# A change to a kernel

A Trainium2 kernel in Tile. Each change is traced through the code before it is run; then its result is given, and at the end why.

## The inputs

The reference program's inputs, by name, type and shape:

~~~text
x: float32 [2708, 512]
adj: float32 [2708, 2708]
L0_gnn_W: float32 [512, 512]
L0_gnn_b: float32 [512]
L2_gnn_W_sa: float32 [512, 512]
L2_gnn_a_sa: float32 [1, 1024]
L2_gnn_W_gcnb: float32 [512, 512]
L2_gnn_b_gcnb: float32 [512]
L2_gnn_Wa: float32 [1, 1024]
L2_gnn_ba: float32 [1]
L2_gnn_Wb: float32 [1, 1024]
L2_gnn_bb: float32 [1]
L3_gnn_weight: float32 [512, 512]
~~~

## The kernel

This version passes the check below. Parts that the changes do not touch are left out, as marked.

~~~python
from contextlib import ExitStack, contextmanager
import concourse.bass as bass
import concourse.tile as tile
from concourse import mybir
from concourse.masks import make_identity
from concourse._compat import with_exitstack
F32 = mybir.dt.float32
F32R = mybir.dt.float32r
BF16 = mybir.dt.bfloat16
F16 = mybir.dt.float16
I32 = mybir.dt.int32
AF = mybir.ActivationFunctionType
ALU = mybir.AluOpType
AX = mybir.AxisListType
PSUM = bass.MemoryType.PSUM
DRAM = bass.MemoryType.DRAM
P = 128
LN_EPS = 1e-5
HEAD_EPS = 1e-12
SUM_EPS = 1e-5
SLOPE = 0.01
MASKED = 1e30
WHOLE128 = 1.5 * 2.0**30
ROOM = (0, 9, 8, 7, 7, 6, 6, 6, 5, 5, 5, 5, 5, 4, 4, 4, 4, 4, 4, 4, 4, 1)
DIRECT = {1: (0, 1), 2: (0,), 3: (0,), 5: (0,), 8: (0,), 9: (0,),
          13: (0,), 14: (0,), 15: (0,), 16: (0,), 17: (0,)}
GROUPS = (
    (1,), (2, 3), (4, 5, 6), (7, 8, 9), (10, 11, 12), (13, 14, 15), (16, 17, 18), (19, 20), (21,),
)
WHOLE3 = 5
AHEAD3 = 5
FETCHES3 = 3
def over_partitions(row: bass.AP, n: int):
    return bass.AP(tensor=row.tensor, offset=row.offset, ap=[[0, P], [1, n]])
@with_exitstack
def dense_layers(
    ctx: ExitStack,
    tc: tile.TileContext,
    x: bass.AP,
    adj: bass.AP,
    adj_t: bass.AP,
    w0_t: bass.AP,
    b0: bass.AP,
    w_sa: bass.AP,
    a_sa: bass.AP,
    w_gcnb: bass.AP,
    b_gcnb: bass.AP,
    wa: bass.AP,
    ba: bass.AP,
    wb: bass.AP,
    bb: bass.AP,
    w3_t: bass.AP,
    out: bass.AP,
):
    nc = tc.nc
    N, D = x.shape
    KC = D // P
    NB = -(-N // P)
    W = 2 * P
    NG = -(-N // W)
    CH = 3
    NFULL = N // P
    AHEAD = 6
    PREP = 2
    def rows(b: int) -> int:
        return min(P, N - b * P)
    def width(g: int) -> int:
        return min(W, N - g * W)
    def blocks(g: int):
        return [b for b in (2 * g, 2 * g + 1) if b < NB]
    parts = [(j, min(CH, NFULL - j), P) for j in range(0, NFULL, CH)]
    if N % P:
        parts.append((NFULL, 1, N % P))
    NPART = len(parts)
    PER_LAYER = NG * NPART
    const = ctx.enter_context(tc.tile_pool(name="const", bufs=1))
    feat = ctx.enter_context(tc.tile_pool(name="feat", bufs=1))
    fa_ctx = ctx.enter_context(ExitStack())
    stream = ctx.enter_context(tc.tile_pool(name="stream", bufs=AHEAD + 1))
    work = ctx.enter_context(tc.tile_pool(name="work", bufs=2))
    small = ctx.enter_context(tc.tile_pool(name="small", bufs=4))
    ps_mm = ctx.enter_context(tc.tile_pool(name="ps_mm", bufs=6, space=PSUM))
    ps_sm = ctx.enter_context(tc.tile_pool(name="ps_sm", bufs=2, space=PSUM))
    fb = [feat.tile([P, D], F32, tag=f"fb{b}", name=f"fb{b}") for b in range(NB)]
    fc = [feat.tile([P, D], F32, tag=f"fc{b}", name=f"fc{b}") for b in range(NB)]
    fa_pool = fa_ctx.enter_context(tc.tile_pool(name="feat_a", bufs=1))
    fa = [fa_pool.tile([P, D], F32, tag=f"fa{b}", name=f"fa{b}") for b in range(NB)]
    ident = const.tile([P, P], F32, name="ident")
    make_identity(nc, ident)
    ident_b = const.tile([P, P], BF16, name="ident_b")
    nc.vector.tensor_copy(ident_b, ident)
    ones = const.tile([P, 1], F32, name="ones")
    nc.vector.memset(ones, 1.0)
    half = const.tile([P, NB], F32, name="half")
    nc.vector.memset(half, 0.5)
    neg_half = const.tile([P, 1], F32, name="neg_half")
    nc.vector.memset(neg_half, -0.5)
    b0_row = const.tile([P, D], F32, name="b0_row")
    nc.scalar.dma_start(b0_row, over_partitions(b0, D))
    bg_row = const.tile([P, D], F32, name="bg_row")
    nc.scalar.dma_start(bg_row, over_partitions(b_gcnb, D))
    ba_col = const.tile([P, 1], F32, name="ba_col")
    nc.scalar.dma_start(ba_col, over_partitions(ba, 1))
    bb_col = const.tile([P, 1], F32, name="bb_col")
    nc.scalar.dma_start(bb_col, over_partitions(bb, 1))
    row_sum = const.tile([P, NB], F32, name="row_sum")
    row_cnt = const.tile([P, NB], F32, name="row_cnt")
    dinv = const.tile([P, NB], F32, name="dinv")
    head = const.tile([P, NB], F32, name="head")
    rdeg = const.tile([P, NB], F32, name="rdeg")
    nc.vector.memset(row_sum, 1.0)
    nc.vector.memset(row_cnt, 1.0)
    cols = const.tile([P, NB, 6], F32, name="cols")
# ... lines 114 to 116 left out
    def load_until(k: int):
        while issued[0] <= min(k, 4 * PER_LAYER - 1):
# ... lines 119 to 122 left out
            t = stream.tile([P, CH, W], F32, tag="adj", name=f"adj{i}")
# ... lines 124 to 131 left out
    def run_layer(layer: int, products, prep, finish):
# ... lines 133 to 135 left out
        for k in range(PER_LAYER):
            for q in range(k, min(k + PREP, PER_LAYER - 1) + 1):
                if q not in ready:
                    load_until(base + q + (AHEAD - PREP))
                    ready[q] = prep(*divmod(q, NPART), chunk_of.pop(base + q))
            g, part = divmod(k, NPART)
            operands = ready.pop(k)
            if part == 0:
                acc = {
                    b: [ps_mm.tile([P, D], F32, tag="mm", name=f"l{layer}_{n}_{b}") for n in products]
# ... lines 146 to 164 left out
    def transposed(pool, src, b: int, dt, eye, name: str):
        m = rows(b)
        ps = ps_sm.tile([P, KC, P], dt, tag="sm", name=f"{name}p{b}")
        for k in range(KC):
            nc.tensor.transpose(ps[:, k, :m], src[:m, k * P : (k + 1) * P], eye[:m, :m])
        t = pool.tile([P, KC, P], dt, tag=name, name=f"{name}{b}", bufs=2)
        nc.scalar.copy(t[:, :, :m], ps[:, :, :m])
        return t
    def project(xt, b: int, weight, name: str):
        m = rows(b)
        ps = ps_mm.tile([P, D], F32, tag="mm", name=f"{name}{b}")
        for k in range(KC):
            nc.tensor.matmul(
                ps[:m, :], xt[:, k, :m], weight[:, k, :], start=(k == 0), stop=(k == KC - 1)
            )
        return ps
    def as_row(dst, src, name: str):
        for b0_ in range(0, NB, KC):
            ps = ps_sm.tile([P, KC * P], F32, tag="sm", name=f"{name}{b0_}")
            n = 0
            for b in range(b0_, min(b0_ + KC, NB)):
                m = rows(b)
                nc.tensor.transpose(
                    ps[:, n : n + m], src(b)[:m].to_broadcast([m, P]), ident[:m, :m]
                )
                n += m
            nc.scalar.copy(dst[:, b0_ * P : b0_ * P + n], ps[:, :n])
    def layernorm(dst, t, m: int, name: str):
        st = small.tile([P, 6], F32, tag="st", name=f"st_{name}")
        nc.vector.bn_stats(st[:m], t[:m])
        mv = small.tile([P, 2], F32, tag="mv", name=f"mv_{name}")
        nc.vector.bn_aggr(mv[:m], st[:m])
        rs = small.tile([P, 1], F32, tag="rs", name=f"rs_{name}")
        nc.vector.tensor_scalar(rs[:m], mv[:m, 1:2], LN_EPS, None, op0=ALU.add)
        nc.gpsimd.tensor_tensor(rs[:m], rs[:m], neg_half[:m], op=ALU.pow)
        nc.vector.tensor_scalar(
            dst[:m], t[:m], mv[:m, 0:1], rs[:m], op0=ALU.subtract, op1=ALU.mult
        )
    def weights(dst, src):
        nc.scalar.dma_start(dst, src.rearrange("(k p) o -> p k o", p=P))
    with tc.tile_pool(name="pre0", bufs=1) as pre:
        w0 = pre.tile([P, KC, D], F32, name="w0")
        weights(w0, w0_t)
        for b in range(NB):
            m = rows(b)
            nc.scalar.dma_start(fb[b][:m], x[b * P : b * P + m, :])
            ar = pre.tile([P, N], F32, tag="arow", name=f"arow{b}", bufs=2)
# ... lines 212 to 230 left out
    def finish0(b, ps):
        m = rows(b)
        t = work.tile([P, D], F32, tag="t", name=f"t0_{b}")
        nc.vector.tensor_tensor(t[:m], ps[:m], fc[b][:m], op=ALU.add)
        nc.vector.scalar_tensor_tensor(
            t[:m], t[:m], dinv[:m, b : b + 1], fb[b][:m], op0=ALU.mult, op1=ALU.add
        )
        layernorm(fa[b], t, m, f"0_{b}")
    run_layer(0, ["y"], lambda g, part, a: [[(a, fc)]], finish0)
    with tc.tile_pool(name="l1", bufs=1) as l1:
        head_row = l1.tile([P, N], F32, name="head_row")
        as_row(head_row, lambda b: head[:, b : b + 1], "head_")
        def prep1(g, part, a):
            j0, nj, r = parts[part]
            w = width(g)
            inc = l1.tile([P, CH, W], F32, tag="inc", name=f"inc{g}_{part}", bufs=PREP + 2)
            row = head_row[:r, None, g * W : g * W + w].to_broadcast([r, nj, w])
            av = a[:r, :nj, :w]
            nc.vector.scalar_tensor_tensor(
                inc[:r, :nj, :w], av, 0.0, row, op0=ALU.is_gt, op1=ALU.mult
            )
            nc.vector.tensor_tensor(inc[:r, :nj, :w], inc[:r, :nj, :w], av, op=ALU.add)
            return [[(inc, fa)]]
        def finish1(b, ps):
            m = rows(b)
            t = work.tile([P, D], F32, tag="t", name=f"t1_{b}")
            nc.vector.scalar_tensor_tensor(
                t[:m], ps[:m], rdeg[:m, b : b + 1], fa[b][:m], op0=ALU.mult, op1=ALU.add
            )
            layernorm(fb[b], t, m, f"1_{b}")
        run_layer(1, ["e"], prep1, finish1)
    with tc.tile_pool(name="l2", bufs=1) as l2:
        sl_row = l2.tile([P, N], F32, name="sl_row")
        with tc.tile_pool(name="pre2", bufs=1) as pre:
            wsa = pre.tile([P, KC, D], F32, name="wsa")
            weights(wsa, w_sa)
            wg = pre.tile([P, KC, D], F32, name="wg")
            weights(wg, w_gcnb)
            a_rows = pre.tile([P, 2 * D], F32, name="a_rows")
            nc.scalar.dma_start(a_rows, over_partitions(a_sa, 2 * D))
            vrows = pre.tile([4 * KC, P], F32, name="vrows")
            nc.scalar.dma_start(vrows[: 2 * KC], wa.rearrange("o (c q) -> (o c) q", q=P))
            nc.scalar.dma_start(vrows[2 * KC :], wb.rearrange("o (c q) -> (o c) q", q=P))
            vec = pre.tile([P, 6, KC], F32, name="vec")
            pv = ps_sm.tile([P, KC * P], F32, tag="sm", name="pv")
            nc.tensor.transpose(pv[:, : 4 * KC], vrows, ident[: 4 * KC, : 4 * KC])
            nc.vector.tensor_copy(vec[:, 0:4, :].rearrange("p t k -> p (t k)"), pv[:, : 4 * KC])
            for s in range(2):
                for k in range(KC):
                    scr = work.tile([P, D], F32, tag="t", name=f"scr{s}_{k}")
# ... lines 281 to 284 left out
            for b in range(NB):
# ... lines 286 to 289 left out
                pc = ps_sm.tile([P, KC * P], F32, tag="sm", name=f"pc{b}")
# ... lines 291 to 300 left out
        with tc.tile_pool(name="main2", bufs=2) as main:
            sums = {}
            def prep2(g, part, a):
# ... lines 304 to 306 left out
                if part == 0:
                    sums[g] = [
                        main.tile([P, W], F32, tag=f"sum_{n}", name=f"sum_{n}{g}") for n in "eab"
                    ]
                se, sa, sb = sums[g]
                z = main.tile([P, CH, W], F32, tag="z", name=f"z{g}_{part}", bufs=2)
# ... lines 313 to 319 left out
                e = main.tile([P, CH, W], F32, tag="e", name=f"e{g}_{part}", bufs=PREP + 2)
# ... lines 321 to 339 left out
            def finish2(b, p_b, p_a):
                m = rows(b)
                g, ib = divmod(b, 2)
                pc = ps_sm.tile([P, KC * P], F32, tag="sm", name=f"ps2_{b}")
# ... lines 344 to 347 left out
                att = small.tile([P, 4], F32, tag="att", name=f"att{b}")
# ... lines 349 to 355 left out
                t = work.tile([P, D], F32, tag="t", name=f"t2_{b}")
# ... lines 357 to 368 left out
    l3 = ctx.enter_context(tc.tile_pool(name="l3", bufs=1))
    xw = [l3.tile([P, D], F32R, tag=f"xw{b}", name=f"xw{b}") for b in range(NB)]
    with tc.tile_pool(name="pre3", bufs=1) as pre:
        bw = pre.tile([P, KC, D], BF16, name="bw")
        for k in range(KC):
            w3 = pre.tile([P, D], F32, tag="w3", name=f"w3_{k}")
            nc.scalar.dma_start(w3, w3_t[k * P : (k + 1) * P, :])
            neg = pre.tile([P, D], F32, tag="neg", name=f"neg{k}")
# ... lines 377 to 380 left out
        for b in range(NB):
            m = rows(b)
            bx = pre.tile([P, D], BF16, tag="bx", name=f"bx{b}", bufs=2)
# ... lines 384 to 387 left out
    def prep3(g, part, a):
        j0, nj, r = parts[part]
        w = width(g)
        av = a[:r, :nj, :w]
        hi = l3.tile([P, CH, W], F32R, tag="hi", name=f"hi{g}_{part}", bufs=PREP + 2)
        lo = l3.tile([P, CH, W], F32R, tag="lo", name=f"lo{g}_{part}", bufs=PREP + 2)
        nc.scalar.copy(hi[:r, :nj, :w], av)
        nc.vector.tensor_tensor(
            lo[:r, :nj, :w], av, hi[:r, :nj, :w].bitcast(F32), op=ALU.subtract
        )
        return [[(lo, xw), (hi, xw)]]
    def finish3(b, ps):
        m = rows(b)
        t = work.tile([P, D], F32, tag="t", name=f"t3_{b}")
        nc.vector.scalar_tensor_tensor(
            t[:m], ps[:m], 0.0, fb[b][:m], op0=ALU.max, op1=ALU.add
        )
        o = work.tile([P, D], F32, tag="o", name=f"o{b}")
        layernorm(o, t, m, f"3_{b}")
        nc.scalar.dma_start(out[b * P : b * P + m, :], o[:m])
    run_layer(3, ["o"], prep3, finish3)
@with_exitstack
def sparse_layers(ctx, tc, x, adj, adj_t, w0_t, b0, w_sa, a_sa, w_gcnb, b_gcnb, wa, ba, wb, bb, w3_t,
                  out, over):
    nc = tc.nc
    N, D = x.shape
    KC = D // P
    NB = -(-N // P)
    PAD = N
    FW = D + 4
    def rows(b: int) -> int:
        return min(P, N - b * P)
    def direct(b: int):
        return tuple(range(NB)) if b == 0 else DIRECT.get(b, ())
    def tiles(b: int) -> int:
        return len(direct(b)) + ROOM[b]
    const = ctx.enter_context(tc.tile_pool(name="s_const", bufs=1))
    feat = ctx.enter_context(tc.tile_pool(name="s_feat", bufs=1))
    small = ctx.enter_context(tc.tile_pool(name="s_small", bufs=4))
    dram = ctx.enter_context(tc.tile_pool(name="s_dram", bufs=1, space=DRAM))
    f = [feat.tile([P, FW], F32, tag=f"f{b}", name=f"f{b}") for b in range(NB)]
    f0_other = feat.tile([P, FW], F32, tag="f0_other", name="f0_other")
    first = [f[0], f0_other]
    packed = [feat.tile([P, NB, P], F32, tag="a0", name="a0")] + [
        feat.tile([P, tiles(b), rows(b)], F32, tag=f"a{b}", name=f"a{b}") for b in range(1, NB)
    ]
    index_of = {
        g[0]: const.tile([P, sum(ROOM[b] for b in g)], I32, tag=f"i{g[0]}", name=f"i{g[0]}")
# ... lines 436 to 441 left out
    y_rows = dram.tile([PAD + P, D], F32, tag="y_rows", name="y_rows")
    x1_rows = dram.tile([PAD + P, D], F32, tag="x1_rows", name="x1_rows")
    x2_rows = dram.tile([PAD + P, FW], F32, tag="x2_rows", name="x2_rows")
    xw_rows = dram.tile([PAD + P, D], F16, tag="xw_rows", name="xw_rows")
    ident = const.tile([P, P], F32, name="s_ident")
    make_identity(nc, ident)
    ones = const.tile([P, 1], F32, name="s_ones")
    nc.vector.memset(ones, 1.0)
    ones_b = const.tile([P, 1], BF16, name="s_ones_b")
    nc.vector.memset(ones_b, 1.0)
    neg_half = const.tile([P, 1], F32, name="s_neg_half")
    nc.vector.memset(neg_half, -0.5)
    row_sum = const.tile([P, NB], F32, name="s_row_sum")
    nc.vector.memset(row_sum, 1.0)
    dinv = const.tile([P, NB], F32, name="s_dinv")
    rdeg = const.tile([P, NB], F32, name="s_rdeg")
    found = const.tile([P, NB], F32, name="s_found")
    nc.vector.memset(found, 0.0)
    dia = const.tile([P, NB], F32, name="s_dia")
    dia_own = const.tile([P, NB], F32, name="s_dia_own")
    nc.vector.memset(dia_own, 0.0)
    dia_pos = const.tile([P, NB], F32, name="s_dia_pos")
    own0 = const.tile([P, NB], F32, name="s_own0")
    own1 = const.tile([P, NB], F32, name="s_own1")
    head0_row = const.tile([P, P], F32, name="s_head0_row")
    vl_row = const.tile([P, D], F32, name="s_vl_row")
    for t in (*f, f0_other):
        nc.vector.memset(t[:, D + 1 :], 0.0)
    def own_by_itself(b: int) -> bool:
        return b not in direct(b)
    def gathered(pool, dst_w: int, src, b: int, i: int, dtype=F32):
        t = pool.tile([P, FW if dst_w > D else D], dtype, tag="xg", name=f"xg{b}_{i}")
        nc.gpsimd.indirect_dma_start(
            out=t[:, :dst_w], out_offset=None, in_=src[:, :],
            in_offset=bass.IndirectOffsetOnAxis(ap=index[b][:, i : i + 1], axis=0),
        )
        return t
    @contextmanager
    def in_order():
# ... lines 481 to 485 left out
        for i in traced[start:]:
            if i.engine in ahead:
                tc.add_manual_dep(
# ... lines 489 to 495 left out
    def rsqrt_of(dst, v, m: int, n: int, name: str):
        r = small.tile([P, 2, 4], F32, tag="rsqs", name=f"rsqs_{name}")
        r0, r1 = r[:m, 0, :n], r[:m, 1, :n]
        nc.scalar.activation(r0, v, AF.Sqrt)
        newton(dst, v, r0, r1, n)
    def newton(dst, v, r0, r1, n: int):
        nc.vector.reciprocal(r0, r0)
        if n == 1:
            nc.vector.scalar_tensor_tensor(r1, r0, v, r0, op0=ALU.mult, op1=ALU.mult)
        else:
            nc.vector.tensor_tensor(r1, r0, v, op=ALU.mult)
            nc.vector.tensor_tensor(r1, r1, r0, op=ALU.mult)
        nc.vector.tensor_scalar(r1, r1, -0.5, 1.5, op0=ALU.mult, op1=ALU.add)
        nc.vector.tensor_tensor(dst, r0, r1, op=ALU.mult)
    def layernorm(dst, t, m: int, name: str, on_pool: bool = False, on_act: bool = False):
        st = small.tile([P, 6], F32, tag="st", name=f"st_{name}")
        nc.vector.bn_stats(st[:m], t[:m])
        mv = small.tile([P, 2], F32, tag="mv", name=f"mv_{name}")
        nc.vector.bn_aggr(mv[:m], st[:m])
        rs = small.tile([P, 2], F32, tag="rs", name=f"rs_{name}")
# ... lines 516 to 531 left out
    ps_mm = l01_ps.enter_context(tc.tile_pool(name="s_ps_mm", bufs=2, reuse_waits="tile", space=PSUM))
    l0_ps = ctx.enter_context(ExitStack())
    ps_t = l0_ps.enter_context(
        tc.tile_pool(name="s_ps_t", bufs=1, side="right", reuse_waits="tile", space=PSUM)
    )
    ps_s = l0_ps.enter_context(
        tc.tile_pool(name="s_ps_s", bufs=1, side="right", reuse_waits="tile", space=PSUM)
    )
    l01 = ctx.enter_context(ExitStack())
    heads = l01.enter_context(tc.tile_pool(name="s_heads", bufs=1, reuse_waits="tile"))
    head_row = heads.tile([P, N], F32, name="s_head_row")
    with tc.tile_pool(name="s_pre", bufs=1) as pre:
        TM = max(ROOM)
        TS = max(sum(ROOM[b] for b in g) for g in GROUPS)
        GM = max(len(g) for g in GROUPS)
        NT = NB + 3
        CUT = (NB // 2) * P
        arows = {}
        row_sums = pre.tile([P, NB, 2], F32, name="s_row_sums")
        def place_of_x(b: int):
            return f[b] if b else first[1]
        def load(b: int):
            m = rows(b)
            arows[b] = []
            for c0, c1 in ((0, CUT), (CUT, N)):
                ar = pre.tile([P, CUT], F32, tag="arow", name=f"arow{b}_{c0}", bufs=4)
                nc.sync.dma_start(ar[:m, : c1 - c0], adj[b * P : b * P + m, c0:c1])
                arows[b].append(ar[:m, : c1 - c0])
        def load_x(b: int):
            m = rows(b)
            nc.sync.dma_start(place_of_x(b)[:m, :D], x[b * P : b * P + m, :])
            nc.sync.dma_start(packed[0][:m, b, :], adj_t[b * P : b * P + m, 0:P])
# ... lines 564 to 567 left out
        w0 = pre.tile([P, KC, D], F32, name="s_w0")
        nc.scalar.dma_start(w0, w0_t.rearrange("(k p) o -> p k o", p=P))
        zero = pre.tile([P, D], F32, tag="y", name="s_zero", bufs=3)[:, :P]
# ... lines 571 to 577 left out
        masked = pre.tile([P, FW - D], F32, name="s_masked")
# ... lines 579 to 582 left out
        tri = pre.tile([P, P], F32, name="s_tri")
# ... lines 584 to 588 left out
        step = pre.tile([P, P], BF16, name="s_step")
# ... lines 590 to 593 left out
        off_dia = pre.tile([P, P], BF16, name="s_off_dia")
        nc.vector.tensor_scalar(off_dia, ident, 0.0, None, op0=ALU.is_equal)
        slot = pre.tile([P, TM * P], mybir.dt.int16, name="s_slot")
        nc.gpsimd.iota(slot, pattern=[[1, TM * P]], base=0, channel_multiplier=0)
        turn_i = pre.tile([P, TM], I32, name="s_turn_i")
        nc.gpsimd.iota(turn_i, pattern=[[P, TM]], base=1, channel_multiplier=1)
        order = pre.tile([P, TM], F32, name="s_order")
        nc.vector.tensor_copy(order, turn_i)
        start_i = pre.tile([P, NB], I32, name="s_start_i")
        nc.gpsimd.iota(start_i, pattern=[[P, NB]], base=-PAD, channel_multiplier=0)
        start = pre.tile([P, NB], F32, name="s_start")
        nc.vector.tensor_copy(start, start_i)
        lane_i = pre.tile([P, GM], I32, name="s_lane_i")
        nc.gpsimd.iota(lane_i, pattern=[[0, GM]], base=0, channel_multiplier=1)
        lane = pre.tile([P, GM], BF16, name="s_lane")
        nc.vector.tensor_copy(lane, lane_i)
        keep = pre.tile([P, GM, NB], BF16, name="s_keep")
        nc.vector.memset(keep, 1.0)
        nc.vector.memset(keep[:, :, 0:1], 0.0)
        def sum_rows(b: int):
            m = rows(b)
            for h, ar in enumerate(arows[b]):
                unused = pre.tile([P, CUT], mybir.dt.uint8, tag="unused", name=f"unused{b}_{h}", bufs=1)
                nc.scalar.activation(
                    unused[:m, : ar.shape[1]], ar, AF.Copy, accum_out=row_sums[:m, b, h : h + 1]
                )
        def degree(b: int):
            m = rows(b)
            deg = small.tile([P, 1], F32, tag="deg", name=f"deg{b}")
            nc.vector.scalar_tensor_tensor(
                deg[:m], row_sums[:m, b, 0:1], 1.0, row_sums[:m, b, 1:2], op0=ALU.add, op1=ALU.add
            )
            degree_of[b] = deg
        degree_of = {}
        def root(b: int):
            m = rows(b)
            deg = degree_of[b]
            root_ = small.tile([P, 2], F32, tag="root", name=f"root{b}")
            nc.scalar.activation(root_[:m, 0:1], deg[:m], AF.Sqrt)
            degree_of[b] = (deg, root_)
        def inverse_root(b: int):
            m = rows(b)
            deg, root_ = degree_of.pop(b)
            newton(dinv[:m, b : b + 1], deg[:m], root_[:m, 0:1], root_[:m, 1:2], 1)
        search = {}
        group_of = {b: g for g in GROUPS for b in g}
        def mark(b: int):
# ... lines 641 to 643 left out
            if i == 0:
                find = ps_s.tile([P, D], F32, tag="find", name=f"find{b}", bufs=2)
# ... lines 646 to 651 left out
            mask = pre.tile([P, NB * P], BF16, tag="mask", name=f"mask{b}", bufs=2)
            nc.vector.memset(mask[:, N:], 0.0)
            for ar, c0 in zip(arows[b], (0, CUT)):
# ... lines 655 to 658 left out
                if own_by_itself(b) and 0 <= own < ar.shape[1]:
# ... lines 660 to 663 left out
                    scr = small.tile([P, P], F32, tag="dia", name=f"dia{b}", bufs=1)
# ... lines 665 to 675 left out
        def own_diagonal(b: int):
            if own_by_itself(b):
                g, m = group_of[b], rows(b)
                nc.vector.scalar_tensor_tensor(
                    dia_own[:m, b : b + 1], search[g]["hits"][:m, g.index(b), b : b + 1], 0.0,
                    dia[:m, b : b + 1], op0=ALU.is_equal, op1=ALU.mult,
                )
        def count(g):
            b0_, G = g[0], len(g)
            hit = small.tile([P, GM, NB], BF16, tag="hit", name=f"hit{b0_}")
            nc.vector.tensor_scalar(hit[:, :G], search[g]["hits"], 0.0, None, op0=ALU.is_gt)
            turn = small.tile([P, GM, NB], F32, tag="turn", name=f"turn{b0_}")
# ... lines 688 to 693 left out
            table = small.tile([P, GM, NT], BF16, tag="table", name=f"table{b0_}")
# ... lines 695 to 697 left out
        def count_partitions(g):
            b0_, G = g[0], len(g)
            nc.tensor.matmul(
                search[g]["before"], tri, found[:, b0_ : b0_ + G], start=True, stop=True
            )
        def steps_of(g):
            b0_, G = g[0], len(g)
            table, diff = search[g]["table"], search[g]["diff"]
            base = small.tile([P, 2, GM], F32, tag="base", name=f"base{b0_}")
            nc.vector.tensor_copy(base[:, 0, :G], search[g]["before"])
# ... lines 708 to 718 left out
        def look_up(g):
            b0_, G = g[0], len(g)
            base, diff = search[g]["base"], search[g]["diff"]
            steps = small.tile([P, GM, NT], BF16, tag="steps", name=f"steps{b0_}")
            nc.scalar.copy(steps[:, :G], diff.rearrange("p (g c) -> p g c", g=G))
            looked = ps_s.tile([P, D], F32, tag="looked", name=f"looked{b0_}", bufs=1)
            T = sum(ROOM[b] for b in g)
            lv = looked[:, : T * NT].rearrange("p (t c) -> p t c", t=T)
            after = pre.tile([P, TS * P], BF16, tag="after", name=f"after{b0_}", bufs=1)
# ... lines 728 to 740 left out
        def keep_looked(g):
            T = sum(ROOM[b] for b in g)
            look = pre.tile([P, TS, NT], F32, tag="look", name=f"look{g[0]}", bufs=2)
            nc.scalar.copy(look[:, :T], search[g]["looked"])
            search[g]["look"] = look
        def list_nodes(g):
            b0_ = g[0]
            T = sum(ROOM[b] for b in g)
            look = search.pop(g)["look"]
            own = small.tile([P, TS], F32, tag="turns", name=f"turns{b0_}")
            at = 0
# ... lines 752 to 770 left out
            row_at = small.tile([P, TS], I32, tag="row_at", name=f"row_at{b0_}")
# ... lines 772 to 785 left out
        def fetch(n: int):
            for b, t, row in to_fetch[:n]:
                nc.gpsimd.indirect_dma_start(
                    out=packed[b][:, t + len(direct(b)), :], out_offset=None, in_=adj_t,
                    in_offset=bass.IndirectOffsetOnAxis(ap=row, axis=0), element_offset=b * P,
                )
            del to_fetch[:n]
        sum0 = ps_mm.tile([P, D], F32, tag="sum0", name="l0_0", bufs=1)
        summed = []
        x_t, y_of = {}, {}
        def transpose_x(b: int):
            m = rows(b)
            xr = place_of_x(b)
            pt = ps_t.tile([P, KC, P], F32, tag="t", name=f"pt0_{b}")
            for k in range(KC):
                nc.tensor.transpose(pt[:, k, :m], xr[:m, k * P : (k + 1) * P], ident[:m, :m])
            x_t[b] = pt
        def keep_transposed(b: int):
            m = rows(b)
            pt = x_t[b]
            xt = pre.tile([P, KC, P], F32, tag="xt", name=f"xt0_{b}", bufs=2)
            nc.scalar.copy(xt[:, :, :m], pt[:, :, :m])
            x_t[b] = xt
        def project0(b: int):
            m = rows(b)
            xt = x_t.pop(b)
            ps = ps_mm.tile([P, D], F32, tag="mm", name=f"y{b}")
            for k in range(KC):
                nc.tensor.matmul(
                    ps[:m], xt[:, k, :m], w0[:, k, :], start=(k == 0), stop=(k == KC - 1)
                )
            y_of[b] = ps
        def scale0(b: int):
            m = rows(b)
            ps = y_of[b]
            y = f[0] if b == 0 else pre.tile([P, D], F32, tag="y", name=f"yt{b}", bufs=3)
            nc.scalar.activation(y[:m, :D], ps[:m], AF.Copy, scale=dinv[:m, b : b + 1])
            nc.scalar.dma_start(y_rows[b * P : b * P + m, :], y[:m, :D])
            y_of[b] = y
        def fold(b: int):
            m = rows(b)
            y, xr = y_of[b], place_of_x(b)
            nc.vector.scalar_tensor_tensor(
                own0[:m, b : b + 1], dia_own[:m, b : b + 1], 1.0, dinv[:m, b : b + 1],
                op0=ALU.add, op1=ALU.mult,
            )
            nc.vector.tensor_tensor(xr[:m, :D], xr[:m, :D], b0_row[:m], op=ALU.add)
            nc.vector.scalar_tensor_tensor(
                xr[:m, :D], y[:m, :D], own0[:m, b : b + 1], xr[:m, :D], op0=ALU.mult, op1=ALU.add
            )
        def grow0(b: int):
            y, m = y_of.pop(b), rows(b)
            nc.tensor.matmul(
                sum0, packed[0][:m, b, :], y[:m, :D], start=(not summed),
                stop=(len(summed) == NB - 1),
            )
            summed.append(b)
        def add_row_sums(g):
            b0_, n, m = g[0], len(g), rows(g[0])
            nc.vector.tensor_tensor(
                row_sum[:m, b0_ : b0_ + n], row_sums[:m, b0_ : b0_ + n, 0],
                row_sums[:m, b0_ : b0_ + n, 1], op=ALU.add,
            )
        counts_of = {}
        def count_positive(g, pool):
            b0_, G, m = g[0], len(g), rows(g[0])
            hr = ps_s.tile([P, D], F32, tag="find", name=f"hr{b0_}", bufs=2)
# ... lines 853 to 858 left out
            for k, b in enumerate(g):
                n, nd = tiles(b), len(direct(b))
                valid = small.tile([P, TM], BF16, tag="valid", name=f"valid{b}")
                nc.vector.tensor_scalar(valid[:, : ROOM[b]], index[b], PAD, None, op0=ALU.is_lt)
                pos = pool.tile([P, max(ROOM) + 2, P], BF16, tag="pos", name=f"pos{b}", bufs=1)
# ... lines 864 to 870 left out
        def head_steps(g):
            b0_, G, m = g[0], len(g), rows(g[0])
            at = slice(b0_, b0_ + G)
            hd = small.tile([P, 3, GM], F32, tag="hd", name=f"hd{b0_}")
            h0, h1, cv = (hd[:m, c, :G] for c in range(3))
            r = small.tile([P, 2, GM], F32, tag="root", name=f"root_h{b0_}")
            r0, r1 = r[:m, 0, :G], r[:m, 1, :G]
            def counts():
                add_row_sums(g)
                if g == (0,):
                    nc.vector.tensor_tensor(cv, counts0[:, 0:1], counts0[:, 1:2], op=ALU.add)
                else:
                    nc.vector.tensor_tensor(
                        cv, counts_of[g][:m, D - GM : D - GM + G], dia_pos[:m, at], op=ALU.add
                    )
                nc.vector.tensor_scalar(h1, cv, HEAD_EPS**2, None, op0=ALU.max)
            def roots():
                nc.scalar.activation(r0, h1, AF.Sqrt)
            def shares():
                newton(h0, h1, r0, r1, G)
                nc.vector.tensor_tensor(h1, cv, h0, op=ALU.mult)
                nc.vector.tensor_tensor(h1, h1, row_sum[:m, at], op=ALU.add)
                nc.vector.reciprocal(rdeg[:m, at], h1)
                if g == (0,):
                    counts_of[g] = ps_s.tile([P, D], F32, tag="find", name="hr0", bufs=2)
                    return
                nc.vector.tensor_tensor(own1[:m, at], h0, dia_pos[:m, at], op=ALU.mult)
                nc.vector.tensor_tensor(own1[:m, at], own1[:m, at], dia_own[:m, at], op=ALU.add)
                nc.vector.tensor_tensor(own1[:m, at], own1[:m, at], rdeg[:m, at], op=ALU.mult)
                nc.vector.tensor_scalar(own1[:m, at], own1[:m, at], 1.0, None, op0=ALU.add)
            def spread():
                hr = counts_of[g]
                for k in range(G):
                    nc.tensor.transpose(
                        hr[:, k * m : (k + 1) * m], hd[:m, 0, k : k + 1].to_broadcast([m, P]),
                        ident[:m, :m],
                    )
            def keep_heads():
                hr = counts_of.pop(g)
                dst = head0_row if g == (0,) else head_row[:, b0_ * P : b0_ * P + G * m]
                nc.scalar.copy(dst, hr[:, : G * m])
            return [counts, roots, shares, spread, keep_heads]
        counts0 = small.tile([P, 2], F32, tag="counts", name="counts0", bufs=1)
        def count_block0():
            for h, ar in enumerate(arows.pop(0)):
                nc.vector.tensor_scalar(
                    ar, ar, 0.0, 0.0, op0=ALU.is_gt, op1=ALU.add, accum_out=counts0[:, h : h + 1]
                )
        last_at = {g: arrival.index(g[-1]) for g in GROUPS}
        NTURN = len(arrival)
        def came(at: int):
            return arrival[at] if 0 <= at < NTURN else None
        def each(action, at: int):
            if 0 <= at < NTURN:
                action(arrival[at])
        def turn(at: int):
            step_of = {at - last_at[g]: g for g in GROUPS}
            def chain(action, since: int):
                if since in step_of:
                    action(step_of[since])
# ... lines 931 to 957 left out
        room = pre.tile([1, NB], F32, name="s_room")
        for b in range(NB):
            nc.vector.memset(room[:, b : b + 1], float(P * ROOM[b]))
        tot = ps_s.tile([P, D], F32, tag="find", name="tot", bufs=2)
        nc.tensor.matmul(tot[0:1, :NB], ones, found, start=True, stop=True)
        n_over = pre.tile([1, 1], F32, name="s_n_over")
# ... lines 964 to 966 left out
    work = ctx.enter_context(tc.tile_pool(name="s_work", bufs=2, side="right", reuse_waits="tile"))
    w2 = ctx.enter_context(ExitStack())
    wp = w2.enter_context(tc.tile_pool(name="s_w2", bufs=1, side="right", reuse_waits="tile"))
    wsa = wp.tile([P, KC, D], F32, name="s_wsa")
    bw = wp.tile([P, KC, D], BF16, name="s_bw")
    vr_row = wp.tile([P, D], F32, name="s_vr_row")
    sequence = [0, 1, NB - 1, *range(2, NB - 1)]
    def features(b: int, i: int, old0):
        j = direct(b)[i]
        return f[j] if j else old0
    sum1 = ps_mm.tile([P, D], F32, tag="sum1", name="l1_0", bufs=1)
    with tc.tile_pool(name="s_l0", bufs=10, reuse_waits="tile") as lp:
        a_row = lp.tile([P, 2, D], F32, tag="a_row", name="s_a_row", bufs=1)
        vec = lp.tile([P, 2, KC], F32, tag="vec", name="s_vec", bufs=1)
        def attention_loads():
            nc.scalar.dma_start(wsa, w_sa.rearrange("(k p) o -> p k o", p=P))
            for s in range(2):
                nc.scalar.dma_start(
                    a_row[:, s, :], over_partitions(a_sa[0, s * D : (s + 1) * D], D)
                )
        def attention_columns(s: int):
            for k in range(KC):
                scr = lp.tile([P, D], F32, tag="scr", name=f"scr{s}_{k}", bufs=1)
                nc.vector.scalar_tensor_tensor(
                    scr, wsa[:, k, :], 1.0, a_row[:, s, :], op0=ALU.mult, op1=ALU.mult,
                    accum_out=vec[:, s, k : k + 1],
                )
        def attention_rows():
            for s, row in enumerate((vl_row, vr_row)):
                pv = ps_t.tile([P, KC, P], F32, tag="t", name=f"pv{s}")
                for k in range(KC):
                    nc.tensor.transpose(
                        pv[:, k, :], vec[:, s, k : k + 1].to_broadcast([P, P]), ident
                    )
                nc.scalar.copy(row.rearrange("p (k i) -> p k i", i=P), pv)
        def signs(k: int):
            w3 = work.tile([P, D], F32, tag="xb", name=f"s_w3_{k}")
            nc.scalar.dma_start(w3, w3_t[k * P : (k + 1) * P, :])
            neg = lp.tile([P, D], F32, tag="scr", name=f"s_neg{k}", bufs=1)
            nc.vector.tensor_scalar(neg, w3, 0.0, None, op0=ALU.is_lt)
            nc.vector.scalar_tensor_tensor(
                bw[:, k, :], w3, 0.0, neg, op0=ALU.is_gt, op1=ALU.subtract
            )
        nc.vector.memset(own1[:, 0:1], 1.0)
        grown1 = []
        def grow1(j: int):
            r = rows(j)
            inc = lp.tile([P, P], F32, tag="inc0", name=f"inc0_{j}", bufs=2)
# ... lines 1015 to 1030 left out
        def several(*actions):
            def act():
                for a in actions:
                    a()
            return act
# ... lines 1036 to 1045 left out
        for at, b in enumerate(sequence):
            m = rows(b)
            if b:
# ... lines 1049 to 1052 left out
                for i, j in enumerate(direct(b)):
                    if j == b:
                        own = lp.tile([P, D], F32, tag="own", name=f"y_own{b}", bufs=1)
# ... lines 1056 to 1060 left out
                ps = ps_mm.tile([P, D], F32, tag="mm", name=f"l0_{b}")
# ... lines 1062 to 1070 left out
            t = work.tile([P, D], F32, tag="t", name=f"t0_{b}")
# ... lines 1072 to 1082 left out
    wp2 = w2.enter_context(tc.tile_pool(name="s_w22", bufs=1, side="right", reuse_waits="tile"))
    vrows = wp2.tile([2 * KC, P], F32, name="s_vrows")
    nc.scalar.dma_start(vrows[:KC], wa[0, :D].rearrange("(c q) -> c q", q=P))
    nc.scalar.dma_start(vrows[KC:], wb[0, :D].rearrange("(c q) -> c q", q=P))
    bab = wp2.tile([P, 2], F32, name="s_bab")
    nc.scalar.dma_start(bab[:, 0:1], over_partitions(ba, 1))
    nc.scalar.dma_start(bab[:, 1:2], over_partitions(bb, 1))
    own_row = wp2.tile([P, 2, D], F32, name="s_own_row")
    nc.scalar.dma_start(own_row[:, 0, :], over_partitions(wa[0, D:], D))
    nc.scalar.dma_start(own_row[:, 1, :], over_partitions(wb[0, D:], D))
    bg_row = wp2.tile([P, D], F32, name="s_bg_row")
    nc.scalar.dma_start(bg_row, over_partitions(b_gcnb, D))
    wg = wp2.tile([P, KC, D], F32, name="s_wg")
    nc.scalar.dma_start(wg, w_gcnb.rearrange("(k p) o -> p k o", p=P))
    wab = wp2.tile([P, 2, KC], F32, name="s_wab")
    l2_ps = ctx.enter_context(ExitStack())
    ps_acc = l2_ps.enter_context(
        tc.tile_pool(name="s_ps_acc", bufs=2, side="right", reuse_waits="tile", space=PSUM)
    )
    state = {}
    def old_new(b: int):
        return (f[b], f[b]) if b else (first[0], first[1])
    def open_block(b: int, pool, ps_pool, tag: str):
        m = rows(b)
        old, _ = old_new(b)
        own = small.tile([P, 5], F32, tag="own", name=f"own{b}")
        for c, row in enumerate((vl_row, own_row[:, 0, :], own_row[:, 1, :])):
            scr = work.tile([P, D], F32, tag="xb", name=f"scr2_{b}_{c}")
# ... lines 1111 to 1115 left out
        slp = ps_pool.tile([P, KC * P], F32, tag=tag, name=f"slp{b}")
        nc.tensor.transpose(slp[:, :m], own[:m, 0:1].to_broadcast([m, P]), ident[:m, :m])
        sl = pool.tile([P, P], F32, tag="sl", name=f"sl{b}")
        nc.vector.tensor_copy(sl[:, :m], slp[:, :m])
        esum = pool.tile([P, P], F32, tag="esum", name=f"esum{b}")
        state[b] = {"own": own, "sl": sl, "esum": esum, "src": {}, "ae": {}, "parts": []}
    def weights_of(ev, av, sl, a, scores, name: str):
        n = len(scores)
        for i, score in enumerate(scores):
            nc.scalar.activation(ev[:, i, :], sl, AF.Identity, bias=score)
        nc.vector.scalar_tensor_tensor(ev, ev, SLOPE, ev, op0=ALU.mult, op1=ALU.max)
        nc.vector.tensor_scalar(av, a, 0.0, MASKED, op0=ALU.is_equal, op1=ALU.mult)
        nc.vector.tensor_tensor(ev, ev, av, op=ALU.add)
        nc.scalar.activation(ev, ev, AF.Exp, scale=-1.0)
    def add_products(b: int, src, ae, r: int, is_first: bool, is_last: bool):
        m = rows(b)
        acc = state[b]["acc"]
        for k in range(KC):
            nc.tensor.matmul(
                acc[:, k, :].rearrange("p (h i) -> p h i", h=2)[:, :, :m],
                src[:r, k * P : (k + 1) * P], ae[:r, :, :m],
                start=(is_first and k % 2 == 0), stop=(is_last and k % 2 == 1),
            )
    def finish1(b: int, ps):
        m = rows(b)
        old, new = (f[b], f[b]) if b else (first[1], first[0])
        t = work.tile([P, D], F32, tag="t", name=f"t1_{b}")
# ... lines 1143 to 1152 left out
    with tc.tile_pool(name="s_l1", bufs=8, reuse_waits="tile") as lp:
        pv = ps_mm.tile([P, D], F32, tag="mm", name="pv2")
        nc.tensor.transpose(pv[:, : 2 * KC], vrows, ident[: 2 * KC, : 2 * KC])
        nc.vector.tensor_copy(wab.rearrange("p t k -> p (t k)"), pv[:, : 2 * KC])
        def grow2(j: int, n: int):
            r = rows(j)
            st = state[0]
            ae = lp.tile([P, 2, P], F32, tag="ae0", name=f"ae0_{j}", bufs=2)
# ... lines 1161 to 1172 left out
        for at, b in enumerate(sequence):
            m = rows(b)
            if b:
# ... lines 1176 to 1178 left out
                ps = ps_mm.tile([P, D], F32, tag="mm", name=f"l1_{b}")
                for i0 in range(0, len(src), 4):
                    n = min(4, len(src) - i0)
                    a = packed[b][:, i0 : i0 + n, :]
                    inc = lp.tile([P, 4, P], F32, tag="inc", name=f"inc{b}_{i0}", bufs=3)
# ... lines 1184 to 1197 left out
            if at == 1:
                open_block(0, wp2, ps_mm, "mm")
                state[0]["acc"] = ps_acc.tile([P, KC, 2 * P], F32, tag="acc", name="acc0")
# ... lines 1201 to 1204 left out
    xw0 = feat.tile([P, D], F32R, tag="xw0", name="xw0")
    with tc.tile_pool(name="s_l2o", bufs=1, reuse_waits="tile") as op, \
            tc.tile_pool(name="s_l2", bufs=2, reuse_waits="tile") as lp, \
            tc.tile_pool(name="s_ps_pr", bufs=2, reuse_waits="tile", space=PSUM) as ps_pr, \
            tc.tile_pool(name="s_ps_s2", bufs=2, reuse_waits="tile", space=PSUM) as ps_s2:
        ident_b = op.tile([P, P], BF16, name="s_ident_b")
        nc.vector.tensor_copy(ident_b, ident)
        CH = 3
        def parts_of_sums(b: int):
            runs = [(i, min(CH, tiles(b) - i)) for i in range(0, tiles(b), CH)]
            return ([None] if own_by_itself(b) else []) + runs
        def prepare(b: int, c: int):
# ... lines 1217 to 1220 left out
            if run is None:
                own = st["own"]
                ae = lp.tile([P, 2, P], F32, tag="aeo", name=f"aeo{b}", bufs=2)
# ... lines 1224 to 1249 left out
            ae = lp.tile([P, CH, 2, P], F32, tag="ae", name=f"ae{b}_{i0}", bufs=3)
# ... lines 1251 to 1263 left out
            else:
                part = lp.tile([P, P], F32, tag="part", name=f"part{b}_{i0}")
# ... lines 1266 to 1270 left out
        def gathered_2(b: int, t: int):
            g = lp.tile([P, FW], F32, tag="xg", name=f"xg2_{b}_{t}", bufs=7)
            nc.gpsimd.indirect_dma_start(
                out=g, out_offset=None, in_=x2_rows[:, :],
                in_offset=bass.IndirectOffsetOnAxis(ap=index[b][:, t : t + 1], axis=0),
            )
            return g
        def accumulate(b: int, c: int):
            m = rows(b)
            st = state[b]
            if c == 0:
                st["acc"] = ps_acc.tile([P, KC, 2 * P], F32, tag="acc", name=f"acc{b}")
            ae, run = st["ae"].pop(c), st["parts"][c]
            last = c == len(st["parts"]) - 1
            if run is None:
# ... lines 1286 to 1292 left out
        def project2(b: int):
# ... lines 1294 to 1296 left out
            pt = op.tile([P, KC, 2, P], F32, tag="pt", name=f"pt2_{b}", bufs=1)
# ... lines 1298 to 1302 left out
            pc = ps_s2.tile([P, KC * P], F32, tag="sm", name=f"pc{b}")
# ... lines 1304 to 1308 left out
            ph = ps_pr.tile([P, D], F32, tag="pr", name=f"ph{b}")
            pg = ps_pr.tile([P, D], F32, tag="pr", name=f"pg{b}")
# ... lines 1311 to 1316 left out
        def finish2(b: int):
# ... lines 1318 to 1321 left out
            att = small.tile([P, 4], F32, tag="att", name=f"att{b}")
# ... lines 1323 to 1330 left out
            t = work.tile([P, D], F32, tag="t", name=f"t2_{b}")
# ... lines 1332 to 1343 left out
            bx = op.tile([P, D], BF16, tag="bx", name=f"bx{b}", bufs=2)
            nc.vector.tensor_scalar(bx[:m], new[:m, :D], 0.0, None, op0=ALU.is_gt)
            st["bx"] = bx
        def sign_product(b: int):
            m = rows(b)
            bx = state.pop(b)["bx"]
            tb = ps_s2.tile([P, KC, P], BF16, tag="sm", name=f"tb{b}")
            for k in range(KC):
                nc.tensor.transpose(tb[:, k, :m], bx[:m, k * P : (k + 1) * P], ident_b[:m, :m])
            xt = op.tile([P, KC, P], BF16, tag="xt3", name=f"xt3_{b}", bufs=2)
            nc.scalar.copy(xt[:, :, :m], tb[:, :, :m])
            px = ps_pr.tile([P, D], F32, tag="pr", name=f"px{b}")
# ... lines 1356 to 1361 left out
            xw = op.tile([P, D], F16, tag="xw", name=f"xw{b}", bufs=2)
# ... lines 1363 to 1365 left out
        def open_and_list(b: int):
            open_block(b, lp, ps_s2, "sm")
            state[b]["parts"] = parts_of_sums(b)
# ... lines 1369 to 1371 left out
        for at, b in enumerate(order2):
# ... lines 1373 to 1396 left out
    with tc.tile_pool(name="s_l3", bufs=11, reuse_waits="tile") as lp, \
            tc.tile_pool(name="s_ps_w", bufs=1, reuse_waits="tile", space=PSUM) as ps_w, \
            tc.tile_pool(name="s_ps_3", bufs=3, reuse_waits="tile", space=PSUM) as ps_3:
        W3 = WHOLE3 * P
        CH3 = 4
        PW = max(CH3 * P, W3)
        def halves_of(a, r: int, w: int, name: str):
            p = lp.tile([P, 2, PW], F32R, tag="parts", name=f"p{name}", bufs=4)
            low, high = p[:r, 0, :w], p[:r, 1, :w]
            nc.scalar.copy(high, a)
            nc.vector.tensor_tensor(low, a, high.bitcast(F32), op=ALU.subtract)
            return p
        turn = [0]
        def widened(t, r: int, name: str):
            g = lp.tile([P, D], F32R, tag="wide", name=f"w{name}", bufs=4)
            turn[0] += 1
            if turn[0] % 3 == 0:
                nc.vector.tensor_copy(g[:r], t[:r])
            else:
                nc.scalar.copy(g[:r], t[:r])
            return g
        moments = []
        def finish3(b: int, ps, more: bool):
            m = rows(b)
            old = f[b] if b else first[1]
            k = len(moments)
            t = work.tile([P, D], F32, tag=("t", "xb")[k], name=f"t3_{b}")
            nc.vector.scalar_tensor_tensor(
                t[:m], ps[:m], 0.0, old[:m, :D], op0=ALU.max, op1=ALU.add
            )
            st = small.tile([P, 6], F32, tag="st", name=f"st_3_{b}")
            nc.vector.bn_stats(st[:m], t[:m])
            mv = moments[0][2] if k else small.tile([P, 2, 2], F32, tag="mv3", name=f"mv_3_{b}")
            nc.vector.bn_aggr(mv[:m, k, :], st[:m])
            moments.append((b, t, mv))
            if more:
                return
            n = len(moments)
            rs = small.tile([P, 2, 2], F32, tag="rs3", name=f"rs_3_{b}")
            mean, v = mv[:m, :n, 0], mv[:m, :n, 1]
            nc.vector.tensor_scalar(v, v, LN_EPS, None, op0=ALU.add)
            rsqrt_of(rs[:m, 0, :n], v, m, n, f"3_{b}")
            nc.vector.scalar_tensor_tensor(
                rs[:m, 1, :n], mean, -1.0, rs[:m, 0, :n], op0=ALU.mult, op1=ALU.mult
            )
            for k, (b, t, _) in enumerate(moments):
                nc.scalar.activation(
                    t[:m], t[:m], AF.Identity, bias=rs[:m, 1, k : k + 1],
                    scale=rs[:m, 0, k : k + 1],
                )
                nc.sync.dma_start(out[b * P : b * P + m, :], t[:m])
            moments.clear()
        sources3 = {}
        def gather3(b: int):
            sources3[b] = [gathered(lp, D, xw_rows, b, t, F32R) for t in range(ROOM[b])]
        order3 = [NB - 1, *range(WHOLE3, NB - 1)]
        gather3(order3[0])
        gather3(order3[1])
        whole = [ps_w.tile([P, D], F32, tag=f"w{b}", name=f"l3_{b}") for b in range(WHOLE3)]
        def whole_tile(j: int):
            r = rows(j)
            if j:
                g = lp.tile([P, D], F16, tag="xs", name=f"xs{j}", bufs=4)
                nc.sync.dma_start(g[:r], xw_rows[j * P : j * P + r, :])
                g = widened(g, r, f"s{j}")
            else:
                g = xw0
            a = lp.tile([P, W3], F32, tag="aw", name=f"aw{j}", bufs=4)
            nc.sync.dma_start(a[:r], adj_t[j * P : j * P + r, :W3])
            p = halves_of(a[:r], r, W3, f"w{j}")
            for b in range(WHOLE3):
                for h in range(2):
                    nc.tensor.matmul(
                        whole[b], p[:r, h, b * P : (b + 1) * P], g[:r, :],
                        start=(j == 0 and h == 0), stop=(j == NB - 1 and h == 1),
                    )
        j = 0
        while j < AHEAD3:
            whole_tile(j)
            j += 1
        due = 0
        for at, b in enumerate(order3):
            m = rows(b)
            xo = lp.tile([P, D], F16, tag="xo", name=f"xo{b}", bufs=3)
            nc.sync.dma_start(xo[:m], xw_rows[b * P : b * P + m, :])
            xo = widened(xo, m, f"o{b}")
            if at + 1 < len(order3) and at:
                gather3(order3[at + 1])
            src = [xw0] * len(direct(b)) + sources3.pop(b)
            ps = ps_3.tile([P, D], F32, tag="mm", name=f"l3_{b}")
            dp = lp.tile([P, 2, P], F32R, tag="dp", name=f"dp{b}", bufs=2)
            nc.scalar.activation(
                dp[:m, 1, :m], ident[:m, :m], AF.Copy, scale=dia_own[:m, b : b + 1]
            )
            nc.vector.scalar_tensor_tensor(
                dp[:m, 0, :m], ident[:m, :m], dia_own[:m, b : b + 1],
                dp[:m, 1, :m].bitcast(F32), op0=ALU.mult, op1=ALU.subtract,
            )
            for h in range(2):
                nc.tensor.matmul(
                    ps[:m], dp[:m, h, :m], xo[:m, :], start=(h == 0), stop=False
                )
            for i0 in range(0, tiles(b), CH3):
                n = min(CH3, tiles(b) - i0)
                p = halves_of(
                    packed[b][:, i0 : i0 + n, :].rearrange("p n i -> p (n i)"), P, n * m,
                    f"{b}_{i0}",
                )
                for i in range(n):
                    for h in range(2):
                        nc.tensor.matmul(
                            ps[:m], p[:, h, i * m : (i + 1) * m], src[i0 + i],
                            start=False, stop=(i0 + i == len(src) - 1 and h == 1),
                        )
            pending = bool(moments)
            finish3(b, ps, not pending and b not in (order3[0], order3[-1]))
            if j == NB and whole and len(moments) == 1:
                finish3(WHOLE3 - len(whole), whole.pop(0), False)
            due += ROOM[b]
            while j < NB and due >= FETCHES3:
                whole_tile(j)
                j += 1
                due -= FETCHES3
@with_exitstack
def kernel_body(
    ctx: ExitStack,
    tc: tile.TileContext,
    x: bass.AP,
    adj: bass.AP,
    adj_t: bass.AP,
    w0_t: bass.AP,
    b0: bass.AP,
    w_sa: bass.AP,
    a_sa: bass.AP,
    w_gcnb: bass.AP,
    b_gcnb: bass.AP,
    wa: bass.AP,
    ba: bass.AP,
    wb: bass.AP,
    bb: bass.AP,
    w3_t: bass.AP,
    out: bass.AP,
):
    nc = tc.nc
    args = (x, adj, adj_t, w0_t, b0, w_sa, a_sa, w_gcnb, b_gcnb, wa, ba, wb, bb, w3_t, out)
    flag = ctx.enter_context(tc.tile_pool(name="flag", bufs=1))
    over = flag.tile([1, 1], I32, name="over")
    sparse_layers(tc, *args, over)
    n_over = nc.values_load(over[0:1, 0:1], min_val=0, max_val=-(-x.shape[0] // P))
    with tc.If(n_over > 0):
        dense_layers(tc, *args)
def kernel(
    x, adj, L0_gnn_W, L0_gnn_b, L2_gnn_W_sa, L2_gnn_a_sa, L2_gnn_W_gcnb, L2_gnn_b_gcnb,
    L2_gnn_Wa, L2_gnn_ba, L2_gnn_Wb, L2_gnn_bb, L3_gnn_weight,
):
    import numpy as np
    import concourse.bacc as bacc
    from concourse.bass_utils import run_bass_kernel_spmd
    given = {
        "x": x,
        "adj": adj,
        "adj_t": np.asarray(adj).T,
        "w0_t": np.asarray(L0_gnn_W).T,
        "b0": L0_gnn_b,
        "w_sa": L2_gnn_W_sa,
        "a_sa": L2_gnn_a_sa,
        "w_gcnb": L2_gnn_W_gcnb,
        "b_gcnb": L2_gnn_b_gcnb,
        "wa": L2_gnn_Wa,
        "ba": L2_gnn_ba,
        "wb": L2_gnn_Wb,
        "bb": L2_gnn_bb,
        "w3_t": np.asarray(L3_gnn_weight).T,
    }
    nc = bacc.Bacc("TRN2", target_bir_lowering=False, num_devices=1)
    arrays, args = {}, []
    for name, a in given.items():
        a = np.ascontiguousarray(a)
        arrays[f"in_{name}_dram"] = a
        args.append(
            nc.dram_tensor(
                f"in_{name}_dram", a.shape, mybir.dt.from_np(a.dtype), kind="ExternalInput"
            ).ap()
        )
    args.append(nc.dram_tensor("out_dram", x.shape, F32, kind="ExternalOutput").ap())
# ... lines 1582 to 1586 left out
~~~

## The check

Each version is built for the chip and then run in the instruction-level simulator with its race detector on. The run must end, and the outputs must be finite and agree with the reference within bounds. A version can fail by a data race, a semaphore race, a deadlock, NaN or inf, wrong values, a read of memory that it has not written, or a refusal by the build. The simulator fills memory that was never written with NaN and refuses most reads of bytes that still belong to an earlier tile. Tile gives a tile its slot at its first write; tiles of one tag take their slots in the order in which the code first writes them, while other ready work may be reordered; a deadlock over slots is found when the kernel is built. The race detector takes semaphore waits and drains, with what follows from them, as order. Queue order serves between TensorE's matmuls and transposes, except in the row-tile case below; on another engine it does not order a compute instruction's write after an earlier compute instruction's read, whatever the distance. It also counts as data races, when nothing orders them, two engines on one PSUM bank and 32-partition quadrant, reads included; two matmuls from different row tiles of one tiling mode into one bank and quadrant; and two Pool instructions in which different Q7 cores both read or both write the same 16 partitions, the cores being counted from each operand's start partition. A wait on an engine's compute instruction covers its earlier compute instructions. Most reads of SBUF or PSUM bytes last written under another tensor's name are refused, padding included.

## Change 1, to the kernel above

~~~diff
--- before.py
+++ after.py
@@ -28,7 +28,7 @@
     (1,), (2, 3), (4, 5, 6), (7, 8, 9), (10, 11, 12), (13, 14, 15), (16, 17, 18), (19, 20), (21,),
 )
 WHOLE3 = 5
-AHEAD3 = 5
+AHEAD3 = 3
 FETCHES3 = 3
 def over_partitions(row: bass.AP, n: int):
     return bass.AP(tensor=row.tensor, offset=row.offset, ap=[[0, P], [1, n]])
~~~

### Trace

1. The diff has one hunk. `AHEAD3 = 5` becomes `AHEAD3 = 3`. It is read only by `while j < AHEAD3: whole_tile(j)` in layer 3. It moves the issue points of `whole_tile`, and with them the first writes of tags "xs", "wide", "aw" and "parts", the matmuls into the PSUM tiles `w0` to `w4`, and the trip on which `j == NB` becomes true.

2. Sizes. `ROOM` has 22 entries and `GROUPS` ends with `(21,)`, so NB = 22. `order3 = [NB - 1, *range(WHOLE3, NB - 1)]` is 21, 5, 6, ..., 20, which is 17 trips. `whole` holds 5 PSUM tiles of [128, D] F32 with bufs=1 and separate tags. `ps_3` has 3 buffers. With D at most 512 that is 5 + 3 = 8 banks, the same as before.

3. Are the tag rings safe with the new order? Each `whole_tile` writes xs (4 slots), wide (4), aw (4) and parts (4), and reads them in its own call. Before the loop there are now trips j = 0, 1, 2. They take three aw slots, three parts slots, and two of xs and wide (j = 0 uses `xw0`). Every buffer's readers are traced in the same call, before the fifth allocation of its tag. No tile of those tags is held across calls, so no slot cycle arises. The "xg" tag is filled by `gather3`, whose positions relative to the loop trips are unchanged: rooms 1 + 6 = 7 up front, then up to 6 + 5 more after each pop, in 11 slots.

4. Are the accumulation groups still complete? `start=(j == 0 and h == 0)` fires in the first call and `stop=(j == NB - 1 and h == 1)` at j = 21. Each `w{b}` has its own bank, so another group's start cannot clear its bits. Whether j reaches 22 depends on `due`.

5. Run `due += ROOM[b]` with `while j < NB and due >= FETCHES3`. Cumulative rooms after each trip: b=21: 1; 5: 7; 6: 13; 7: 19; 8: 24; 9: 29; 10: 34; 11: 39; 12: 44; 13: 48; 14: 52; 15: 56; 16: 60; 17: 64; 18: 68; 19: 72; 20: 76. The calls made so far number floor(sum / 3). The old version needed 22 - 5 = 17 calls, sum 51, met at b=14. The new one needs 22 - 3 = 19 calls, sum 57. At b=15, 56 gives 18 calls and j = 21; at b=16, 60 gives j = 22. All sources are summed, so the groups close.

6. Are all five `whole` tiles then finished? The only consumer is `if j == NB and whole and len(moments) == 1: finish3(WHOLE3 - len(whole), whole.pop(0), False)`. It stands before the `while` of the same trip, so it first sees j = 22 one trip later.

7. Old version, for the count. b=21 flushes alone. Blocks pair as (5,6), (7,8), ..., (13,14). At b=15 `pending` is False, `more` is True, and moments has one entry; j is 22, so whole 0 is finished with it and moments clears. The same happens at b=16, 17, 18 and 19 for whole 1, 2, 3 and 4. At b=20 `more` is False because of `b not in (order3[0], order3[-1])`. The result is five finishes, exactly as many as there are tiles.

8. New version. b=15 leaves one moment, and j is still 20 at the test. b=16 sees `pending` True and flushes 15 and 16; its while then reaches j = 22. b=17 pairs with whole 0, b=18 with whole 1, b=19 with whole 2. At b=20 `pending` is False and `more` is False, so `finish3` flushes it and `moments.clear()` leaves length 0; the test fails. Three tiles are consumed. `whole` still holds blocks 3 and 4.

9. Does anything after the loop drain `whole`? The `while` on `due` is the function's last statement, followed directly by `@with_exitstack` of `kernel_body`. Output rows are written only by `nc.sync.dma_start(out[b * P : b * P + m, :], t[:m])` inside `finish3`. Rows 384 to 639 of `out` are therefore not stored by the sparse path. `dense_layers` would rewrite all rows, but only under `tc.If(n_over > 0)`, an overflow of the rooms. The counting that feeds `n_over` is partly left out; with a graph that fits the rooms it is zero.

10. What does the check then see? The simulator fills unwritten memory with NaN, so the 256 missing rows of `out_dram` hold NaN and the finiteness test fails. If output memory began as zeros instead, the same rows would be wrong values. No race is added by the shift: the tiles keep their dependencies, and unread PSUM tiles add no access.

11. Forecast: the dropped finishes of blocks 3 and 4 are certain on every schedule of the sparse path. They surface as NaN in the output, with wrong finite values as the lesser possibility.

Verdict before the run: it produces NaN or inf (chance of passing: 3 in 100).

### Result

The version produced NaN or inf.

~~~text
output 0 (2708, 512): relative error nan (under 2e-2 is asked for); farthest at (384, 0): nan for -0.6187410354614258; 131072 of 1386496 elements are not finite
~~~

## Trying a fix

Steps 8 and 9 found this fault. The message's 131072 non-finite elements are 256 rows of 512, and (384, 0) is block 3's first row: exactly the blocks 3 and 4 left in `whole`. A repair must finish whatever remains after the loop, keeping `AHEAD3 = 3`.

~~~diff
--- before.py
+++ after.py
@@ -1518,4 +1518,6 @@
                 j += 1
                 due -= FETCHES3
+        while whole:
+            finish3(WHOLE3 - len(whole), whole.pop(0), False)
 @with_exitstack
 def kernel_body(
~~~

After b=20 `moments` is empty and j is 22, so the groups in both remaining PSUM tiles are closed. The drain finishes block 3, then block 4, each alone with n = 1, the path that blocks 21 and 20 already take. It adds no tag and no space, and the pools are still open. The small risk is a wait over the reused "t", "mv3" and "rs3" slots, whose readers all precede. A pass is expected. Chance of passing: 95 in 100.

The patched version passed the check.

The run confirms that finishing the leftover `whole` tiles after the loop is enough with `AHEAD3 = 3`; the patched version was not run on a chip. The patch cures the fault and keeps the whole change. The drain gives up pairing for blocks 3 and 4, each finished alone.

## Why change 1 failed

The rule comes from the code: every tile accumulated in layer 3 needs a call of `finish3`, which holds the only store to `out` in the printed lines of `sparse_layers`. Before the change, completion after b=14 left exactly five trips that could finish a `whole` tile, b=15 to b=19, for five tiles, and no drain stood behind the loop. A chip would be harmed too: no instruction of the sparse path writes those rows there either.

The trace in hindsight. Step 8 decided it, on the room sums of step 5; recounted, both hold.
Step 3 is false at "then up to 6 + 5 more after each pop, in 11 slots". A trip gathers at most one block, at most 6 tiles (the first and the last trip gather none), and `gather3(order3[at + 1])` stands before `sources3.pop(b)`, so blocks 5 and 6 ask for 12 slots between them. The change does not alter this.
Step 10 left open whether the missing rows read as NaN or zeros, and step 9 whether the dense path could rewrite them. The message settles both. The patched version passed with the drain alone, so no second fault lay behind the first in this check.

To carry over. When a lookahead constant shifts the trip on which a producer loop completes, count the trips on which the consumer that waits on that completion can still run, the last trip's special case included, against the number of tiles it must store, or finish after the loop whatever is left.
